# A change to a kernel

A Trainium2 kernel in raw Bass. Each change is traced through the code before it is run; then its result is given, and at the end why.

## The inputs

The reference program's inputs, by name, type and shape:

~~~text
x: float32 [128, 128, 256]
ctx_1024: float32 [128, 128, 256]
L0_xattn_ln1_g: float32 [256]
L0_xattn_ln1_b: float32 [256]
L0_xattn_ln2_g: float32 [256]
L0_xattn_ln2_b: float32 [256]
L0_xattn_ln3_g: float32 [256]
L0_xattn_ln3_b: float32 [256]
L0_xattn_a1_wq: float32 [256, 256]
L0_xattn_a1_wk: float32 [256, 256]
L0_xattn_a1_wv: float32 [256, 256]
L0_xattn_a1_wo: float32 [256, 256]
L0_xattn_a1_bo: float32 [256]
L0_xattn_a2_wq: float32 [256, 256]
L0_xattn_a2_wk: float32 [256, 256]
L0_xattn_a2_wv: float32 [256, 256]
L0_xattn_a2_wo: float32 [256, 256]
L0_xattn_a2_bo: float32 [256]
L0_xattn_ff_w1: float32 [256, 2048]
L0_xattn_ff_b1: float32 [2048]
L0_xattn_ff_w2: float32 [1024, 256]
L0_xattn_ff_b2: float32 [256]
L0_xattn_d_q1: float32 [1]
L0_xattn_d_k1: float32 [1]
L0_xattn_d_v1: float32 [1]
L0_xattn_d_w1: float32 [1]
L0_xattn_d_q2: float32 [1]
L0_xattn_d_k2: float32 [1]
L0_xattn_d_v2: float32 [1]
L0_xattn_d_w2: float32 [1]
~~~

## The kernel

This version passes the check below.

~~~python
from contextlib import ExitStack
import concourse.bass as bass
from concourse import mybir
F32, F32R, BF16, F16 = mybir.dt.float32, mybir.dt.float32r, mybir.dt.bfloat16, mybir.dt.float16
I8, U8, U16, I32 = mybir.dt.int8, mybir.dt.uint8, mybir.dt.uint16, mybir.dt.int32
ALU = mybir.AluOpType
ACT = mybir.ActivationFunctionType
AX = mybir.AxisListType
P = 128
NB, D, H = 128, 256, 16
DH = D // H
C = D // P
GS = 4
TOK = GS * P
NG = NB // GS
FF = 4 * D
FB = FF // P
EPS = 1e-5
SCALE = DH ** -0.5
FP16_1024 = 0x6400
STEPS = 16
LOOP = 10
ACT_SUMS = (2, 2, 2, 1, 1, 1, 0, 1, 0, 1, 0, 1, 0, 1, 2, 2)
JOBS = [
    [("ctxT", 0), ("ctxT", 1), ("down", 2), ("wo2", 2)],
    [("k2", 0), ("down", 3)],
    [("k2", 1), ("v2", 0), ("wo2", 3)],
    [("v2", 1)],
    [("ln2T", 0), ("ln2T", 1), ("wo1", 0)],
    [("ln3T", 0), ("ln3T", 1), ("q2", 0), ("q2", 1)],
    [("gate", 0), ("gate", 1)],
    [("wo1", 1), ("up", 0), ("up", 1), ("ln1T", 0), ("ln1T", 1)],
    [("q1", 0), ("gate", 2), ("gate", 3)],
    [("wo1", 2), ("up", 2), ("up", 3)],
    [("q1", 1), ("gate", 4), ("gate", 5)],
    [("wo1", 3), ("up", 4), ("up", 5)],
    [("k1", 0), ("gate", 6), ("gate", 7)],
    [("up", 6), ("up", 7), ("k1", 1)],
    [("v1", 0), ("down", 0), ("wo2", 0)],
    [("v1", 1), ("down", 1), ("wo2", 1)],
]
FIRST_FULL = 3
def group_of(kind, arg):
    if kind in ("ln1T", "q1", "k1", "v1"):
        return 1
    if kind == "wo1":
        return 0
    if kind in ("ctxT", "k2", "v2", "ln2T", "q2"):
        return -1
    if kind == "wo2":
        return -1 if arg < 2 else -2
    if kind == "down":
        return -2 if arg < 2 else -3
    return -2
class Iteration:
    def __init__(self, i, like):
        self.i, self.like = i, like
        self.jobs = {}
        for step in JOBS:
            for kind, arg in step:
                if 0 <= like + group_of(kind, arg) < NG:
                    self.jobs[kind, arg] = len(self.jobs)
    def has(self, offset):
        return 0 <= self.like + offset < NG
    def step_jobs(self, t):
        return [j for j in JOBS[t] if j in self.jobs]
    def jobs_before(self):
        first = min(self.like, FIRST_FULL)
        before = sum(len(Iteration(k, k).jobs) for k in range(-1, first))
        if self.like <= FIRST_FULL:
            return before
        full = len(Iteration(FIRST_FULL, FIRST_FULL).jobs)
        if self.like < NG - 1:
            return (self.i - FIRST_FULL) * full + before
        return (NG - 1 - FIRST_FULL) * full + before + sum(len(Iteration(k, k).jobs) for k in range(NG - 1, self.like))
    def job(self, kind, arg):
        return self.jobs_before() + self.jobs[kind, arg]
    def bank(self, kind, arg):
        return self.jobs[kind, arg] % 2
    def has_duo(self, t):
        return self.has(0) if t < STEPS // 2 else self.has(-1)
    def duo(self, t):
        if self.like == 0:
            return t
        if self.like == NG:
            return STEPS * (NG - 1) + t
        return self.i * STEPS + (t - STEPS // 2)
    def earlier(self):
        return Iteration(self.i - 1, self.like - 1)
    def ahead(self, t):
        return (self, t) if t < STEPS else (Iteration(self.i + 1, self.like + 1), t - STEPS)
    def back(self, t):
        return (self, t) if t >= 0 else (self.earlier(), t + STEPS)
def build(nc, a, out):
    ctx = ExitStack()
    with ctx:
        def sb(name, shape, dt):
            return ctx.enter_context(nc.sbuf_tensor(name, shape, dt))
        def sem(name):
            return ctx.enter_context(nc.semaphore(name))
        def split(name, shape):
            return sb(name + "_hi", shape, F32R), sb(name + "_lo", shape, F32R)
        W = {k: split(k, [P, C, D]) for k in ("q1", "k1", "v1", "q2", "k2", "v2")}
        W["w1"] = split("w1", [P, C, 2 * FF])
        WO = {k: sb(k, [P, C, D], F32) for k in ("wo1", "wo2")}
        W2 = sb("w2", [P, FB, D], F32)
        ln_g = sb("ln_g", [P, 3, C], F32)
        ln_b = sb("ln_b", [P, 3, C], F32)
        delta = sb("delta", [P, 8], F32)
        inv_delta = sb("inv_delta", [P, 8], F32)
        row_scale = sb("row_scale", [P, 6, C], F32)
        out_scale = sb("out_scale", [P, 2], F32)
        score_scale = sb("score_scale", [P, 2], F32)
        bias_row = sb("bias_row", [P, 3, D], F32)
        v1_bias = sb("v1_bias", [P, D], F32)
        qk_bias = sb("qk_bias", [P, 3, C], F32)
        ff_bias = sb("ff_bias", [P, 2 * FB], F32)
        half_parity = sb("half_parity", [P, 2], F32)
        ident_f = sb("ident_f", [P, P], F32)
        minus_1024 = sb("minus_1024", [P, P], BF16)
        minus_half = sb("minus_half", [P, GS], F32)
        xin = sb("xin", [P, GS, D], F32)
        xr = sb("xr", [P, GS, D], F32)
        xa = sb("xa", [P, GS, D], F32)
        xb2 = sb("xb2", [P, GS, D], F32)
        x2 = sb("x2", [P, GS, D], F32)
        xb3 = sb("xb3", [P, GS, D], F32)
        bn = sb("bn", [P, 3, GS, 6], F32)
        mv = sb("mv", [P, 3, GS, 2], F32)
        var_eps = sb("var_eps", [P, 3, GS], F32)
        rstd = sb("rstd", [P, 3, GS], F32)
        neg_mean = sb("neg_mean", [P, 3, GS], F32)
        offset = sb("offset", [P, 3, GS], F32)
        hq_hi, hq_lo = split("hq", [P, C, TOK])
        hf_hi, hf_lo = split("hf", [P, C, TOK])
        q8 = sb("q8", [P, 2, 2, TOK], I8)
        v8 = sb("v8", [P, 2, D], I8)
        qb = [sb(f"qb{s}", [P, C, TOK], BF16) for s in (1, 2)]
        km = [sb(f"km{s}", [P, C, 2, TOK], BF16) for s in (1, 2)]
        vp = [sb(f"vp{s}", [P, GS, 2, H // 2, 32], BF16) for s in (1, 2)]
        o = sb("o", [P, 2, C, P], F32)
        gelu = sb("gelu", [P, 4, TOK], F32)
        y = sb("y", [P, FB, TOK], F32)
        ex = sb("ex", [P, 2, 1024], F32)
        negmax = sb("negmax", [P, 2, 8], F32)
        shift = sb("shift", [P, 2, 8], F32)
        total = sb("total", [P, 2, 8], F32)
        inv_total = sb("inv_total", [P, 2, 8], F32)
        pn = sb("pn", [P, 2, 1024], U16)
        pt = sb("pt", [P, 2, 8, P], F16)
        S = ctx.enter_context(nc.psum_tensor("S", [P, 4, 512], F32))
        O = ctx.enter_context(nc.psum_tensor("O", [P, 512], F32))
        L = [ctx.enter_context(nc.psum_tensor(f"L{b}", [P, 512], F32)) for b in range(2)]
        par_in = sem("par_in"); w_in = sem("w_in"); const_done = sem("const_done"); const_pool = sem("const_pool")
        par_done = sem("par_done"); w_raw_used = sem("w_raw_used"); w_step = sem("w_step")
        x_in = sem("x_in"); ctx_in = sem("ctx_in"); xr_in = sem("xr_in"); out_done = sem("out_done")
        job_done = sem("job_done")
        emptied = [sem(f"emptied{b}") for b in range(2)]
        scores_done = sem("scores_done"); pv_done = sem("pv_done")
        max_done = sem("max_done"); shift_done = sem("shift_done"); exp_done = sem("exp_done")
        total_done = sem("total_done"); inv_done = sem("inv_done"); norm_done = sem("norm_done")
        pt_in = [sem(f"pt_in{r}") for r in range(2)]; o_done = sem("o_done")
        hi_done = {k: sem(f"{k}_hi") for k in ("ctxT", "ln1T", "ln2T", "ln3T")}
        bn_done = [sem(f"bn_done{s}") for s in (1, 2, 3)]
        mv_done = [sem(f"mv_done{s}") for s in (1, 2, 3)]
        eps_done = [sem(f"eps_done{s}") for s in (1, 2, 3)]
        rstd_done = [sem(f"rstd_done{s}") for s in (1, 2, 3)]
        norm_x = [sem(f"norm_x{s}") for s in (1, 2, 3)]
        qk_cast = [sem(f"qk_cast{s}") for s in (1, 2)]
        v_cast = [sem(f"v_cast{s}") for s in (1, 2)]
        xb1_done = sem("xb1_done"); xb2_done = sem("xb2_done")
        xb3_done = sem("xb3_done")
        w2_in = sem("w2_in")
        pool_waited = sem("pool_waited"); dve_waited = sem("dve_waited"); sp_waited = sem("sp_waited")
        x_v = a["x"].rearrange("(g b) s d -> g s b d", b=GS)
        ctx_v = a["ctx_1024"].rearrange("(g b) s d -> g s b d", b=GS)
        out_v = out.rearrange("(g b) s d -> g s b d", b=GS)
        def of_group(view, g):
            if isinstance(g, int):
                return view[g]
            return view[bass.ds(g, 1)].rearrange("o s b d -> (o s) b d")
        def wait(eng, s, value):
            if not isinstance(value, int) or value > 0:
                eng.wait_ge(s, value)
        def run(eng, body):
            for i in range(-1, FIRST_FULL):
                body(Iteration(i, i))
            with eng.Fori(FIRST_FULL, NG - 1) as i:
                body(Iteration(i, LOOP))
            for i in range(NG - 1, NG + 3):
                body(Iteration(i, i))
        def half_before(it):
            if it.like == LOOP:
                return (it.i - FIRST_FULL) * (len(it.jobs) // 2) + Iteration(FIRST_FULL, FIRST_FULL).jobs_before() // 2
            return it.jobs_before() // 2
        def wait_emptied(eng, it, kind, arg):
            eng.wait_ge(emptied[it.bank(kind, arg)], half_before(it) + it.jobs[kind, arg] // 2 + 1)
        def wait_bank(eng, it, kind, arg):
            wait(eng, emptied[it.bank(kind, arg)], half_before(it) + it.jobs[kind, arg] // 2)
        def wait_all_before(eng, it):
            for b in range(2):
                wait(eng, emptied[b], half_before(it))
        def wait_x2(eng, it):
            wait_emptied(eng, it, "wo2", 3)
            if it.bank("wo2", 2) != it.bank("wo2", 3):
                wait_emptied(eng, it, "wo2", 2)
        def unit(it, t):
            if it.like == 0:
                return t // 2
            if it.like == NG:
                return (STEPS * (NG - 1) + t) // 2
            return it.i * (STEPS // 2) + (t - STEPS // 2) // 2
        def wo_unit(it, kind, s):
            if kind == "wo1":
                return it, 2 * s
            return (it, 8 + 2 * s) if s < 2 else (it.earlier(), 8 + 2 * s)
        def cast_order(kind, arg):
            return {"q1": 0, "k1": 2, "k2": 0, "q2": 2}[kind] + arg
        block = ctx.enter_context(nc.Block())
        stage = ex[:, :, :].rearrange("p r n -> p (r n)")
        w_dram = {
            "q1": "a1_wq", "k1": "a1_wk", "v1": "a1_wv", "wo1": "a1_wo",
            "q2": "a2_wq", "k2": "a2_wk", "v2": "a2_wv", "wo2": "a2_wo",
        }
        PIECES = [["q1", "k1", "v1", "wo1"], ["q2", "k2", "v2", "wo2"], ["w1", 0], ["w1", 1]]
        @block.sync
        def _(sp):
            sp.sem_inc(out_done, 16)
            with nc.allow_non_contiguous_dma(reason="small parameters, once"):
                for s in range(3):
                    sp.dma_start(ln_g[:, s, :], a[f"ln{s + 1}_g"].rearrange("(c p) -> p c", p=P)).then_inc(par_in, 16)
                    sp.dma_start(ln_b[:, s, :], a[f"ln{s + 1}_b"].rearrange("(c p) -> p c", p=P)).then_inc(par_in, 16)
                for n, k in enumerate(("q1", "k1", "v1", "w1", "q2", "k2", "v2", "w2")):
                    sp.dma_start(delta[:, n:n + 1], a[f"d_{k}"].rearrange("(o n) -> o n", o=1).to_broadcast([P, 1])).then_inc(par_in, 16)
                for n, k in enumerate(("a1_bo", "a2_bo", "ff_b2")):
                    sp.dma_start(bias_row[:, n, :], a[k].rearrange("(o n) -> o n", o=1).to_broadcast([P, D])).then_inc(par_in, 16)
                sp.dma_start(ff_bias[:, :], a["ff_b1"].rearrange("(m p) -> p m", p=P)).then_inc(par_in, 16)
            for n, piece in enumerate(PIECES):
                wait(sp, w_step, n)
                if piece[0] == "w1":
                    sp.dma_start(stage, a["ff_w1"][piece[1] * P:(piece[1] + 1) * P, :]).then_inc(w_in, 64)
                else:
                    for j, k in enumerate(piece):
                        sp.dma_start(stage[:, j * C * D:(j + 1) * C * D].rearrange("p (c n) -> p c n", c=C),
                                     a[w_dram[k]].rearrange("(c p) n -> p c n", p=P)).then_inc(w_in, 16)
            sp.dma_start(W2[:, :, :], a["ff_w2"].rearrange("(f p) n -> p f n", p=P)).then_inc(w2_in, 16)
            def store(it, g, s):
                wait_emptied(sp, it, "down", 2 * s)
                sp.sem_inc(sp_waited, 1)
                wait_emptied(sp, it, "down", 2 * s + 1)
                sp.sem_inc(sp_waited, 1)
                sp.dma_start(of_group(out_v, g)[:, 2 * s:2 * s + 2, :], xb3[:, 2 * s:2 * s + 2, :]).then_inc(out_done, 16)
            def turn(it, t):
                n, r = it.duo(t), t % 2
                sp.wait_ge(norm_done, n + 1)
                sp.sem_inc(sp_waited, 1)
                wait(sp, pv_done, n - 1)
                sp.sem_inc(sp_waited, 1)
                sp.dma_start_transpose(pt[:, r, :, :], pn[:, r, :].bitcast(F16)).then_inc(pt_in[r], 16)
            def body(it):
                i = it.i
                for t in range(STEPS):
                    b, bt = it.back(t - 2)
                    if b.has_duo(bt):
                        turn(b, bt)
                    if t == 1 and it.earlier().has(-2):
                        store(it.earlier(), i - 3, 0)
                    if t == 1 and it.has(1):
                        wait(sp, job_done, it.job("ctxT", 1) + 1 if it.has(-1) else it.jobs_before())
                        sp.sem_inc(sp_waited, 1)
                        sp.dma_start(xin[:, :, :], of_group(x_v, i + 1)).then_inc(x_in, 16)
                    if t == 3 and it.has(-3):
                        store(it, i - 3, 1)
                    if t == 8 and it.has(0):
                        wait(sp, job_done, it.job("ln1T", 1) + 1 if it.has(1) else it.job("ctxT", 1) + 1)
                        sp.sem_inc(sp_waited, 1)
                        sp.dma_start(xin[:, :, :], of_group(ctx_v, i)).then_inc(ctx_in, 16)
                    if t == 13 and it.has(1):
                        if it.has(0):
                            wait_emptied(sp, it, "wo1", 3)
                            sp.sem_inc(sp_waited, 1)
                            wait_emptied(sp, it, "wo1", 2)
                        sp.sem_inc(sp_waited, 1)
                        sp.dma_start(xr[:, :, :], of_group(x_v, i + 1)).then_inc(xr_in, 16)
            run(sp, body)
            sp.wait_ge(out_done, NG * 2 * 16 + 16)
        @block.tensor
        def _(pe):
            bias_wide = gelu[:, 0, 0:C * P].rearrange("p (c n) -> p c n", c=C)
            pe.wait_ge(par_done, 1)
            for n, piece in enumerate(PIECES):
                pe.wait_ge(w_in, 64 * (n + 1))
                if piece[0] == "q1":
                    for j in range(2):
                        for m in range(C):
                            for c in range(C):
                                pe.matmul(L[0][:, j * C + m:j * C + m + 1],
                                          stage[:, (j * C + c) * D + m * P:(j * C + c) * D + (m + 1) * P],
                                          ln_b[:, 0, c:c + 1], start=c == 0, stop=c == C - 1)
                    for c in range(C):
                        last = pe.matmul(L[1][:, 0:D], bias_wide[:, c, :], stage[:, (2 * C + c) * D:(2 * C + c + 1) * D],
                                         start=c == 0, stop=c == C - 1)
                elif piece[0] == "q2":
                    for m in range(C):
                        for c in range(C):
                            last = pe.matmul(L[0][:, 2 * C + m:2 * C + m + 1], stage[:, c * D + m * P:c * D + (m + 1) * P],
                                             ln_b[:, 1, c:c + 1], start=c == 0, stop=c == C - 1)
                elif piece[0] == "w1":
                    c = piece[1]
                    for m in range(2 * FB):
                        last = pe.matmul(O[:, c * 2 * FB + m:c * 2 * FB + m + 1], stage[:, m * P:(m + 1) * P],
                                         ln_b[:, 2, c:c + 1], start=True, stop=True)
                last.then_inc(w_raw_used, 1)
            pe.wait_ge(w_step, len(PIECES))
            pe.wait_ge(w2_in, 16)
            def transposes(it, kind, c, src):
                for s in range(GS):
                    last = pe.transpose(L[it.bank(kind, c)][:, s * P:(s + 1) * P], src[:, s, c * P:(c + 1) * P], ident_f[:, :])
                last.then_inc(job_done, 1)
            def three_passes(dst, w, h, blocks, start_free=True):
                n = 0
                for c in range(blocks):
                    for x, y in ((0, 0), (0, 1), (1, 0)):
                        last = pe.matmul(dst, w(x, c), h(y, c), start=n == 0, stop=n == 3 * blocks - 1)
                        n += 1
                return last
            def feature_job(it, kind, arg, w, m, h):
                three_passes(L[it.bank(kind, arg)][:, :], lambda x, c: W[w][x][:, c, m * P:(m + 1) * P],
                             lambda y, c: h[y][:, c, :], C).then_inc(job_done, 1)
            def token_job(it, kind, arg, w, h, blocks):
                for s in range(2):
                    tok = slice((2 * arg + s) * P, (2 * arg + s + 1) * P)
                    last = three_passes(L[it.bank(kind, arg)][:, s * D:(s + 1) * D], lambda x, c: h[x][:, c, tok],
                                        lambda y, c: W[w][y][:, c, :], blocks)
                last.then_inc(job_done, 1)
            def whole_job(it, kind, arg, h, w, blocks):
                dst = L[it.bank(kind, arg)][:, 0:D]
                for c in range(blocks):
                    last = pe.matmul(dst, h(c), w(c), start=c == 0, stop=c == blocks - 1)
                last.then_inc(job_done, 1)
            hq, hf = (hq_hi, hq_lo), (hf_hi, hf_lo)
            def wait_transposed(it, kind, arg, source):
                for c in range(C):
                    if it.bank(source, c) != it.bank(kind, arg):
                        wait_emptied(pe, it, source, c)
            def job(it, kind, arg):
                i = it.i
                wait_bank(pe, it, kind, arg)
                if kind == "ctxT":
                    pe.wait_ge(ctx_in, (i - 1) * 16 + 16)
                    transposes(it, kind, arg, xin)
                elif kind == "ln1T":
                    pe.wait_ge(norm_x[0], i + 2)
                    transposes(it, kind, arg, xin)
                elif kind == "ln2T":
                    pe.wait_ge(norm_x[1], i)
                    transposes(it, kind, arg, xa)
                elif kind == "ln3T":
                    pe.wait_ge(norm_x[2], i - 1)
                    transposes(it, kind, arg, x2)
                elif kind in ("q1", "k1", "q2", "k2"):
                    wait_transposed(it, kind, arg, {"q1": "ln1T", "k1": "ln1T", "q2": "ln2T", "k2": "ctxT"}[kind])
                    feature_job(it, kind, arg, kind, arg, hq)
                elif kind in ("v1", "v2"):
                    wait_transposed(it, kind, arg, {"v1": "ln1T", "v2": "ctxT"}[kind])
                    token_job(it, kind, arg, kind, hq, C)
                elif kind in ("gate", "up"):
                    wait_transposed(it, kind, arg, "ln3T")
                    feature_job(it, kind, arg, "w1", arg + (FB if kind == "gate" else 0), hf)
                elif kind == "down":
                    if arg < 2:
                        wait_emptied(pe, it, "up", FB - 2)
                        wait_emptied(pe, it, "up", FB - 1)
                    tok = slice(arg * P, (arg + 1) * P)
                    whole_job(it, kind, arg, lambda c: y[:, c, tok], lambda c: W2[:, c, :], FB)
                else:
                    src, step = wo_unit(it, kind, arg)
                    pe.wait_ge(o_done, unit(src, step) + 1)
                    r = (step // 2) % 2
                    whole_job(it, kind, arg, lambda c: o[:, r, c, :], lambda c: WO[kind][:, c, :], C)
            def scores(it, t):
                n, att, s, hf_ = it.duo(t), t // 8, t // 2 % GS, t % 2
                wait(pe, exp_done, (n - 1) * 2)
                pe.wait_ge(qk_cast[att], (it.i - att + 1) * 4)
                for q in range(2):
                    p = 2 * hf_ + q
                    rows = slice(32 * p, 32 * p + 32)
                    for c in range(C):
                        last = pe.matmul(S[:, p, c * 256:(c + 1) * 256].rearrange("p (h k) -> p h k", h=2),
                                         qb[att][rows, c, s * P:(s + 1) * P], km[att][rows, c, :, s * P:(s + 1) * P],
                                         start=True, stop=True)
                last.then_inc(scores_done, 1)
            def pv(it, t):
                n, att, s, hf_, r = it.duo(t), t // 8, t // 2 % GS, t % 2, t % 2
                if hf_ == 0:
                    wait(pe, o_done, unit(it, t))
                    pe.wait_ge(v_cast[att], (it.i - att + 1) * 2)
                    for c in range(C):
                        for par in range(2):
                            pe.matmul(O[:, c * P:(c + 1) * P], vp[att][:, s, par, 4 * c:4 * c + 4, :].rearrange("p a n -> p (a n)"),
                                      minus_1024[:, :], start=(c, par) == (0, 0), stop=False, skip_group_check=True)
                pe.wait_ge(pt_in[r], (unit(it, t) + 1) * 16)
                for q in range(2):
                    p = 2 * hf_ + q
                    for c in range(C):
                        for par in range(2):
                            last = pe.matmul(O[32 * p:32 * p + 32, c * P:(c + 1) * P],
                                             vp[att][:, s, par, 4 * c + p, :], pt[:, r, 4 * q + 2 * c + par, :],
                                             start=False, stop=True, skip_group_check=True)
                last.then_inc(pv_done, 1)
            def body(it):
                for t in range(STEPS):
                    f, ft = it.ahead(t + 1)
                    if t % 2 == 0 and f.has_duo(ft):
                        scores(f, ft)
                    b, bt = it.back(t - 2)
                    jobs = it.step_jobs(t)
                    head = 0 if t % 2 == 0 and jobs and jobs[0][0][:2] == "wo" else 1
                    for j in jobs[:head]:
                        job(it, *j)
                    tail = 3 if jobs and jobs[0][0].endswith("T") else 2
                    for j in jobs[head:tail]:
                        job(it, *j)
                    f, ft = it.ahead(t + 2)
                    if t % 2 == 0 and f.has_duo(ft):
                        scores(f, ft)
                    for j in jobs[tail:]:
                        job(it, *j)
                    if b.has_duo(bt):
                        pv(b, bt)
            run(pe, body)
        @block.scalar
        def _(act):
            scale_reg = [act.alloc_register(f"score_scale{s}") for s in (1, 2)]
            act.wait_ge(par_done, 1)
            for s in range(2):
                act.reg_load(scale_reg[s], score_scale[0:1, s:s + 1].bitcast(I32))
            def exps(it, t, q):
                n, r, att = it.duo(t), t % 2, t // 8
                if q == 0:
                    act.wait_ge(shift_done, n + 1)
                    wait(act, norm_done, n - 1)
                for h in range(4 * q, 4 * q + 4):
                    kw = {"accum_out": total[:, r, h:h + 1]} if q >= 2 - ACT_SUMS[t] else {}
                    last = act.activation(ex[:, r, h * P:(h + 1) * P], S[:, 2 * r + q, (h % 4) * P:(h % 4 + 1) * P],
                                          ACT.Exp, bias=shift[:, r, h:h + 1], scale=scale_reg[att], **kw)
                last.then_inc(exp_done, 1)
            def o_out(it, t):
                act.wait_ge(pv_done, it.duo(t) + 1)
                act.activation(o[:, t // 2 % 2, :, :].rearrange("p c n -> p (c n)"), O[:, 0:C * P],
                               ACT.Copy).then_inc(o_done, 1)
            def job(it, kind, arg):
                i, bank = it.i, it.bank(kind, arg)
                if kind in ("ctxT", "ln1T", "ln2T", "ln3T"):
                    act.wait_ge(job_done, it.job(kind, arg) + 1)
                    dst = hf_hi if kind == "ln3T" else hq_hi
                    act.activation(dst[:, arg, :], L[bank][:, :], ACT.Copy).then_inc(hi_done[kind], 1)
                elif kind in ("q1", "k1", "q2", "k2"):
                    st = int(kind[1]) - 1
                    g = i + group_of(kind, arg)
                    k = cast_order(kind, arg)
                    act.wait_ge(job_done, it.job(kind, arg) + 1)
                    wait(act, qk_cast[st], g * 4 + k - 1)
                    col = {"q1": 0, "k1": 1, "q2": 2}.get(kind)
                    bias = 0.0 if col is None else qk_bias[:, col, arg:arg + 1]
                    act.activation(q8[:, st, k % 2, :], L[bank][:, :], ACT.Identity, bias=bias).then_inc(emptied[bank], 1)
                elif kind == "gate":
                    act.wait_ge(job_done, it.job(kind, arg) + 1)
                    act.activation(gelu[:, arg % 4, :], L[bank][:, :], ACT.Gelu,
                                   bias=ff_bias[:, FB + arg:FB + arg + 1]).then_inc(emptied[bank], 1)
            def ln_norm(st, x, g):
                act.wait_ge(rstd_done[st], g + 1)
                for s in range(GS):
                    last = act.activation(x[:, s, :], x[:, s, :], ACT.Identity, scale=rstd[:, st, s:s + 1],
                                          bias=offset[:, st, s:s + 1])
                last.then_inc(norm_x[st], 1)
            def layer_norms(it, t):
                i = it.i
                if t == 3 and it.has(-1):
                    act.wait_ge(xb2_done, i)
                    ln_norm(1, xa, i - 1)
                if t == 2 and it.has(1):
                    ln_norm(0, xin, i + 1)
                if t == 4 and it.has(-2):
                    act.wait_ge(xb3_done, i - 1)
                    ln_norm(2, x2, i - 2)
            def body(it):
                for t in range(STEPS):
                    jobs = it.step_jobs(t)
                    early = 2 if jobs and jobs[0][0].endswith("T") else 0
                    for q in range(2):
                        if it.has_duo(t):
                            exps(it, t, q)
                        if q == 0:
                            for j in jobs[:early]:
                                job(it, *j)
                    b, bt = it.back(t - 3)
                    if bt % 2 and b.has_duo(bt):
                        o_out(b, bt)
                    for j in jobs[early:]:
                        job(it, *j)
                    layer_norms(it, t)
            run(act, body)
        @block.vector
        def _(dve):
            done = [0]
            def chain(ins):
                ins.then_inc(const_done, 1)
                done[0] += 1
                dve.wait_ge(const_done, done[0])
            chain(dve.memset(half_parity[:, 0:1], 0.0))
            chain(dve.memset(half_parity[:, 1:2], 1.0))
            for p in range(4):
                chain(dve.memset(half_parity[32 * p:32 * p + DH, 0:1], 1.0))
                chain(dve.memset(half_parity[32 * p:32 * p + DH, 1:2], 0.0))
            chain(dve.memset(minus_1024[:, :], -1024.0))
            chain(dve.memset(minus_half[:, :], -0.5))
            for s in range(2):
                chain(dve.memset(vp[s][:, :, :, :, :], 0.0))
            dve.wait_ge(par_in, 16 * 18)
            bias_wide = gelu[:, 0, 0:C * P].rearrange("p (c n) -> p c n", c=C)
            chain(dve.tensor_copy(bias_wide, ln_b[:, 0, :].unsqueeze(2).to_broadcast([P, C, P])))
            chain(dve.reciprocal(inv_delta[:, :], delta[:, :]))
            for n, (stg, d) in enumerate(((0, 0), (0, 1), (0, 2), (1, 4))):
                chain(dve.tensor_scalar(row_scale[:, n, :], ln_g[:, stg, :], inv_delta[:, d:d + 1], None, ALU.mult))
            for n, d in ((4, 5), (5, 6)):
                chain(dve.tensor_copy(row_scale[:, n, :], inv_delta[:, d:d + 1].to_broadcast([P, C])))
            for s in range(2):
                chain(dve.tensor_tensor(out_scale[:, s:s + 1], delta[:, 4 * s + 3:4 * s + 4], delta[:, 4 * s + 2:4 * s + 3], ALU.mult))
                chain(dve.tensor_scalar(score_scale[:, s:s + 1], delta[:, 4 * s:4 * s + 1], delta[:, 4 * s + 1:4 * s + 2], SCALE,
                                        ALU.mult, ALU.mult))
            dve.wait_ge(const_pool, 2)
            dve.memset(pn[:, :, :], FP16_1024).then_inc(par_done, 1)
            def split_weight(name, src, sel, scale):
                hi, lo = W[name]
                for c, col in scale:
                    last = dve.tensor_scalar(src[:, c], src[:, c], col, None, ALU.mult)
                if scale:
                    chain(last)
                chain(dve.tensor_copy(sel(hi), src))
                return dve.tensor_tensor(sel(lo), src, sel(hi).bitcast(F32), ALU.subtract)
            used = 0
            for n, piece in enumerate(PIECES):
                dve.wait_ge(w_in, 64 * (n + 1))
                used += 1
                dve.wait_ge(w_raw_used, used)
                if n == 0:
                    chain(dve.tensor_scalar(v1_bias[:, :], L[1][:, 0:D], inv_delta[:, 2:3], None, ALU.mult))
                    for j in range(2):
                        chain(dve.tensor_scalar(qk_bias[:, j, :], L[0][:, j * C:(j + 1) * C], inv_delta[:, j:j + 1], None, ALU.mult))
                if n == 1:
                    chain(dve.tensor_scalar(qk_bias[:, 2, :], L[0][:, 2 * C:3 * C], inv_delta[:, 4:5], None, ALU.mult))
                if n == 3:
                    for c in range(C):
                        chain(dve.tensor_tensor(ff_bias[:, :], O[:, c * 2 * FB:(c + 1) * 2 * FB], ff_bias[:, :], ALU.add))
                if piece[0] == "w1":
                    c = piece[1]
                    last = split_weight("w1", stage.rearrange("p (c n) -> p c n", c=1), lambda x: x[:, c:c + 1, :],
                                 [(0, ln_g[:, 2, c:c + 1])])
                else:
                    for j, k in enumerate(piece):
                        src = stage[:, j * C * D:(j + 1) * C * D].rearrange("p (c n) -> p c n", c=C)
                        if k[0] == "w":
                            last = dve.tensor_scalar(WO[k][:, :, :], src, out_scale[:, n:n + 1], None, ALU.mult)
                        else:
                            rs = ("q1", "k1", "v1", "q2", "k2", "v2").index(k)
                            cols = [(c, row_scale[:, rs, c:c + 1]) for c in range(C)]
                            last = split_weight(k, src, lambda x: x[:, :, :], cols)
                last.then_inc(w_step, 1)
                dve.wait_ge(w_step, n + 1)
            def heads(ap):
                return ap.rearrange("p (h k) -> p h k", k=P)
            def row_max(it, t):
                n, r = it.duo(t), t % 2
                dve.wait_ge(scores_done, n + 1)
                wait(dve, exp_done, (n - 1) * 2)
                dve.tensor_reduce(negmax[:, r, :], heads(S[:, 2 * r:2 * r + 2, :].rearrange("p a n -> p (a n)")), AX.X, ALU.max,
                                  negate=True).then_inc(max_done, 1)
            def max_shift(it, t):
                n, r = it.duo(t), t % 2
                dve.wait_ge(max_done, n + 1)
                dve.tensor_scalar(shift[:, r, :], negmax[:, r, :], score_scale[:, t // 8:t // 8 + 1], None,
                                  ALU.mult).then_inc(shift_done, 1)
            def total_count(it, t):
                made = [k for k in range(STEPS) if ACT_SUMS[k] < 2]
                done = len([k for k in made if k <= t])
                half = len([k for k in made if k < STEPS // 2])
                if it.like == 0:
                    return done
                return it.i * len(made) - (len(made) - half) + done - (half if it.like == NG else 0)
            def row_sum(it, t):
                n, r = it.duo(t), t % 2
                dve.wait_ge(exp_done, (n + 1) * 2)
                m = 8 - 4 * ACT_SUMS[t]
                if m:
                    dve.tensor_reduce(total[:, r, 0:m], heads(ex[:, r, 0:m * P]), AX.X, ALU.add).then_inc(total_done, 1)
            def sum_inverse(it, t):
                n, r = it.duo(t), t % 2
                if ACT_SUMS[t] < 2:
                    dve.wait_ge(total_done, total_count(it, t))
                wait(dve, norm_done, n - 1)
                dve.reciprocal(inv_total[:, r, :], total[:, r, :]).then_inc(inv_done, 1)
            def cast(it, kind, arg):
                st = int(kind[1]) - 1
                k = cast_order(kind, arg)
                wait_emptied(dve, it, kind, arg)
                last_scores(it, st)
                src = q8[:, st, k % 2, :]
                if kind[0] == "q":
                    dve.tensor_copy(qb[st][:, arg, :], src).then_inc(qk_cast[st], 1)
                else:
                    dve.tensor_scalar(km[st][:, arg, 0, :], src, half_parity[:, 0:1], None, ALU.mult)
                    dve.tensor_scalar(km[st][:, arg, 1, :], src, half_parity[:, 1:2], None,
                                      ALU.mult).then_inc(qk_cast[st], 1)
            def job(it, kind, arg):
                i, bank = it.i, it.bank(kind, arg)
                g = i + group_of(kind, arg)
                if kind in ("ctxT", "ln1T", "ln2T", "ln3T"):
                    dve.wait_ge(job_done, it.job(kind, arg) + 1)
                    dve.wait_ge(hi_done[kind], g * C + arg + 1)
                    hi, lo = (hf_hi, hf_lo) if kind == "ln3T" else (hq_hi, hq_lo)
                    dve.tensor_tensor(lo[:, arg, :], L[bank][:, :], hi[:, arg, :].bitcast(F32),
                                      ALU.subtract).then_inc(emptied[bank], 1)
                elif kind in ("v1", "v2"):
                    st = int(kind[1]) - 1
                    dve.wait_ge(job_done, it.job(kind, arg) + 1)
                    wait(dve, v_cast[0], v_casts(it, st, arg, 0))
                    wait(dve, v_cast[1], v_casts(it, st, arg, 1))
                    src = L[bank][:, :].rearrange("p (s n) -> p s n", s=2)
                    if st == 0:
                        dve.tensor_tensor(v8[:, :, :], src, v1_bias[:, :].unsqueeze(1).to_broadcast([P, 2, D]),
                                          ALU.add).then_inc(emptied[bank], 1)
                    else:
                        dve.tensor_copy(v8[:, :, :], src).then_inc(emptied[bank], 1)
                    wait_emptied(dve, it, kind, arg)
                    last_products(it, st)
                    for par in range(2):
                        v_in = v8[:, :, :].rearrange("p s (a h d) -> p s a h d", h=2, d=DH)[:, :, :, par, :]
                        v_out = vp[st][:, 2 * arg:2 * arg + 2, par, :, par * DH:(par + 1) * DH]
                        last = dve.tensor_copy(v_out, v_in)
                    last.then_inc(v_cast[st], 1)
                elif kind == "wo1":
                    dve.wait_ge(job_done, it.job(kind, arg) + 1)
                    dve.wait_ge(xb1_done, g + 1)
                    dve.tensor_tensor(xa[:, arg, :], L[bank][:, 0:D], xr[:, arg, :], ALU.add).then_inc(emptied[bank], 1)
                elif kind == "wo2":
                    dve.wait_ge(job_done, it.job(kind, arg) + 1)
                    dve.wait_ge(xb2_done, g + 1)
                    dve.tensor_tensor(x2[:, arg, :], L[bank][:, 0:D], xb2[:, arg, :], ALU.add).then_inc(emptied[bank], 1)
                elif kind == "up":
                    dve.wait_ge(job_done, it.job(kind, arg) + 1)
                    wait_emptied(dve, it, "gate", arg)
                    dve.scalar_tensor_tensor(out=y[:, arg, :], in0=L[bank][:, :], scalar=ff_bias[:, arg:arg + 1],
                                             in1=gelu[:, arg % 4, :], op0=ALU.add, op1=ALU.mult).then_inc(emptied[bank], 1)
                elif kind == "down":
                    dve.wait_ge(job_done, it.job(kind, arg) + 1)
                    dve.wait_ge(xb3_done, g + 1)
                    dve.tensor_tensor(xb3[:, arg, :], L[bank][:, 0:D], xb3[:, arg, :], ALU.add).then_inc(emptied[bank], 1)
            def v_casts(it, st, arg, other):
                if other == st:
                    return (it.i + (1 if st == 0 else -1)) * 2 + arg
                if st == 0:
                    return it.i * 2 if it.has(-1) else 0
                return (it.i + 1) * 2 if it.has(0) else NG * 2
            def last_scores(it, st):
                if st == 0 and it.has(0):
                    dve.wait_ge(scores_done, it.duo(7) + 1)
                if st == 1 and it.earlier().has(-1):
                    dve.wait_ge(scores_done, it.earlier().duo(15) + 1)
            def last_products(it, st):
                if st == 0 and it.has(0):
                    dve.wait_ge(pv_done, it.duo(7) + 1)
                if st == 1 and it.earlier().has(-1):
                    dve.wait_ge(pv_done, it.earlier().duo(15) + 1)
            def ln_stats(it, st, x, g):
                for s in range(GS):
                    last = dve.bn_stats(bn[:, st, s, :], x[:, s, :])
                last.then_inc(bn_done[st], 1)
                dve.wait_ge(bn_done[st], g + 1)
                dve.sem_inc(dve_waited, 1)
                for s in range(GS):
                    last = dve.bn_aggr(mv[:, st, s, :], bn[:, st, s, :])
                last.then_inc(mv_done[st], 1)
            def late(it, t, kind, arg):
                jobs = it.step_jobs(t)
                n = len(jobs)
                while n > 0 and jobs[n - 1][0] in ("wo1", "wo2", "down") and jobs[n - 1] != ("wo2", 3):
                    n -= 1
                return (kind, arg) in jobs[n:]
            def layer_norms(it, t):
                i = it.i
                if t == 0 and it.has(-1):
                    wait_all_before(dve, it)
                    ln_stats(it, 1, xa, i - 1)
                if t == 2 and it.has(-2):
                    wait_x2(dve, it)
                    ln_stats(it, 2, x2, i - 2)
                if t == 1 and it.has(1):
                    dve.wait_ge(x_in, (i + 2) * 16)
                    ln_stats(it, 0, xin, i + 1)
            def body(it):
                for t in range(STEPS):
                    b1, t1 = it.back(t - 1)
                    if b1.has_duo(t1):
                        row_sum(b1, t1)
                    for j in b1.step_jobs(t1):
                        if late(b1, t1, *j):
                            job(b1, *j)
                    if b1.has_duo(t1):
                        sum_inverse(b1, t1)
                    f, ft = it.ahead(t + 1)
                    if f.has_duo(ft):
                        row_max(f, ft)
                    jobs = [j for j in it.step_jobs(t) if not late(it, t, *j)]
                    turns = 2 if jobs and jobs[0][0].endswith("T") else 0
                    if t % 2 and jobs and jobs[0][0] == "wo1":
                        turns = 1
                    for j in jobs[:turns]:
                        job(it, *j)
                    if f.has_duo(ft):
                        max_shift(f, ft)
                    for kind, arg in b1.step_jobs(t1):
                        if kind in ("q1", "k1", "q2", "k2"):
                            cast(b1, kind, arg)
                    for j in jobs[turns:]:
                        job(it, *j)
                    layer_norms(it, t)
            run(dve, body)
        @block.gpsimd
        def _(pool):
            pool.memset(ident_f[:, :], 0.0).then_inc(const_pool, 1)
            pool.wait_ge(const_pool, 1)
            pool.affine_select(out=ident_f[:, :], in_=ident_f[:, :], compare_op=ALU.not_equal, fill=1.0, base=0,
                               pattern=[[-1, P]], channel_multiplier=1).then_inc(const_pool, 1)
            pool.wait_ge(par_done, 1)
            def normalise(it, t):
                n, r, att = it.duo(t), t % 2, t // 8
                pool.wait_ge(inv_done, n + 1)
                wait(pool, pt_in[r], unit(it, t) * 16)
                pool.sem_inc(pool_waited, 1)
                low = pn[:, r, :].bitcast(U8).rearrange("p (h k b) -> p h k b", k=P, b=2)
                for h in range(8):
                    last = pool.tensor_scalar(low[:, h, :, 0], ex[:, r, h * P:(h + 1) * P],
                                              inv_total[:, r, h:h + 1], inv_delta[:, 4 * att + 3:4 * att + 4],
                                              ALU.mult, ALU.mult)
                last.then_inc(norm_done, 1)
            def ln_rstd(it, st, g):
                pool.wait_ge(mv_done[st], g + 1)
                wait(pool, norm_x[st], g)
                pool.sem_inc(pool_waited, 1)
                pool.tensor_scalar(neg_mean[:, st, :], mv[:, st, :, 0], -1.0, None, ALU.mult)
                pool.tensor_scalar(var_eps[:, st, :], mv[:, st, :, 1], EPS, None, ALU.add).then_inc(eps_done[st], 1)
                pool.wait_ge(eps_done[st], 2 * g + 1)
                pool.tensor_tensor(rstd[:, st, :], var_eps[:, st, :], minus_half[:, :], ALU.pow).then_inc(eps_done[st], 1)
                pool.wait_ge(eps_done[st], 2 * g + 2)
                pool.tensor_tensor(offset[:, st, :], neg_mean[:, st, :], rstd[:, st, :], ALU.mult).then_inc(rstd_done[st], 1)
            def with_bias(dst, src, n):
                return pool.tensor_tensor(dst[:, :, :], src[:, :, :], bias_row[:, n, :].unsqueeze(1).to_broadcast([P, GS, D]),
                                          ALU.add)
            def body(it):
                i = it.i
                for t in range(STEPS):
                    b1, t1 = it.back(t - 1)
                    if t == 0 and it.has(0):
                        pool.wait_ge(xr_in, (i + 1) * 16)
                        with_bias(xr, xr, 0).then_inc(xb1_done, 1)
                    if b1.has_duo(t1):
                        normalise(b1, t1)
                    if t == 1 and it.has(-1):
                        ln_rstd(it, 1, i - 1)
                    if t == 1 and it.has(1):
                        ln_rstd(it, 0, i + 1)
                    if t == 2 and it.has(-1):
                        if it.has(-2):
                            wait_x2(pool, it)
                        else:
                            wait_all_before(pool, it)
                        with_bias(xb2, xa, 1).then_inc(xb2_done, 1)
                    if t == 3 and it.has(-2):
                        ln_rstd(it, 2, i - 2)
                        wait_x2(pool, it)
                        pool.wait_ge(out_done, (i - 2) * 32 + 16)
                        with_bias(xb3, x2, 2).then_inc(xb3_done, 1)
            run(pool, body)
_INS = ["x", "ctx_1024", "ln1_g", "ln1_b", "ln2_g", "ln2_b", "ln3_g", "ln3_b", "a1_wq", "a1_wk", "a1_wv", "a1_wo", "a1_bo",
        "a2_wq", "a2_wk", "a2_wv", "a2_wo", "a2_bo", "ff_w1", "ff_b1", "ff_w2", "ff_b2",
        "d_q1", "d_k1", "d_v1", "d_w1", "d_q2", "d_k2", "d_v2", "d_w2"]
def kernel(**inputs):
    import numpy as np
    import concourse.bacc as bacc
    from concourse.bass_utils import run_bass_kernel_spmd
    nc = bacc.Bacc("TRN2", target_bir_lowering=False, num_devices=1)
    arrays, aps = {}, {}
    for name in _INS:
        full = name if name in ("x", "ctx_1024") else "L0_xattn_" + name
        arr = np.ascontiguousarray(inputs[full])
        arrays["in_" + name] = arr
        aps[name] = nc.dram_tensor("in_" + name, arr.shape, mybir.dt.from_np(arr.dtype), kind="ExternalInput").ap()
    out = nc.dram_tensor("out", (NB, P, D), F32, kind="ExternalOutput").ap()
    build(nc, aps, out)
    return run_bass_kernel_spmd(nc, [arrays], core_ids=[0]).results[0]["out"]
~~~

## The check

Each version is built for the chip and then run in the instruction-level simulator with its race detector on. The run must end, and the outputs must be finite and agree with the reference within bounds. A version can fail by a data race, a semaphore race, a deadlock, NaN or inf, wrong values, a read of memory that it has not written, or a refusal by the build. The simulator fills memory that was never written with NaN and refuses most reads of bytes that still belong to an earlier tile. The race detector takes semaphore waits and drains, with what follows from them, as order. Queue order serves between TensorE's matmuls and transposes, except in the row-tile case below; on another engine it does not order a compute instruction's write after an earlier compute instruction's read, whatever the distance. It also counts as data races, when nothing orders them, two engines on one PSUM bank and 32-partition quadrant, reads included; two matmuls from different row tiles of one tiling mode into one bank and quadrant; and two Pool instructions in which different Q7 cores both read or both write the same 16 partitions, the cores being counted from each operand's start partition. A wait on an engine's compute instruction covers its earlier compute instructions. Most reads of SBUF or PSUM bytes last written under another tensor's name are refused, padding included.

## Change 1, to the kernel above

~~~diff
--- before.py
+++ after.py
@@ -17,9 +17,9 @@
 FB = FF // P
 EPS = 1e-5
 SCALE = DH ** -0.5
-FP16_1024 = 0x6400
 STEPS = 16
 LOOP = 10
+NL = 3
 ACT_SUMS = (2, 2, 2, 1, 1, 1, 0, 1, 0, 1, 0, 1, 0, 1, 2, 2)
 JOBS = [
     [("ctxT", 0), ("ctxT", 1), ("down", 2), ("wo2", 2)],
@@ -76,7 +76,7 @@
     def job(self, kind, arg):
         return self.jobs_before() + self.jobs[kind, arg]
     def bank(self, kind, arg):
-        return self.jobs[kind, arg] % 2
+        return self.jobs[kind, arg] % NL
     def has_duo(self, t):
         return self.has(0) if t < STEPS // 2 else self.has(-1)
     def duo(self, t):
@@ -117,7 +117,6 @@
         ff_bias = sb("ff_bias", [P, 2 * FB], F32)
         half_parity = sb("half_parity", [P, 2], F32)
         ident_f = sb("ident_f", [P, P], F32)
-        minus_1024 = sb("minus_1024", [P, P], BF16)
         minus_half = sb("minus_half", [P, GS], F32)
         xin = sb("xin", [P, GS, D], F32)
         xr = sb("xr", [P, GS, D], F32)
@@ -150,12 +149,12 @@
         pt = sb("pt", [P, 2, 8, P], F16)
         S = ctx.enter_context(nc.psum_tensor("S", [P, 4, 512], F32))
         O = ctx.enter_context(nc.psum_tensor("O", [P, 512], F32))
-        L = [ctx.enter_context(nc.psum_tensor(f"L{b}", [P, 512], F32)) for b in range(2)]
+        L = [ctx.enter_context(nc.psum_tensor(f"L{b}", [P, 512], F32)) for b in range(NL)]
         par_in = sem("par_in"); w_in = sem("w_in"); const_done = sem("const_done"); const_pool = sem("const_pool")
         par_done = sem("par_done"); w_raw_used = sem("w_raw_used"); w_step = sem("w_step")
         x_in = sem("x_in"); ctx_in = sem("ctx_in"); xr_in = sem("xr_in"); out_done = sem("out_done")
         job_done = sem("job_done")
-        emptied = [sem(f"emptied{b}") for b in range(2)]
+        emptied = [sem(f"emptied{b}") for b in range(NL)]
         scores_done = sem("scores_done"); pv_done = sem("pv_done")
         max_done = sem("max_done"); shift_done = sem("shift_done"); exp_done = sem("exp_done")
         total_done = sem("total_done"); inv_done = sem("inv_done"); norm_done = sem("norm_done")
@@ -189,17 +188,26 @@
                 body(Iteration(i, LOOP))
             for i in range(NG - 1, NG + 3):
                 body(Iteration(i, i))
-        def half_before(it):
-            if it.like == LOOP:
-                return (it.i - FIRST_FULL) * (len(it.jobs) // 2) + Iteration(FIRST_FULL, FIRST_FULL).jobs_before() // 2
-            return it.jobs_before() // 2
+        def uses(it, b):
+            return (len(it.jobs) - b + NL - 1) // NL
+        def used_before(it, b):
+            first = min(it.like, FIRST_FULL)
+            before = sum(uses(Iteration(k, k), b) for k in range(-1, first))
+            if it.like <= FIRST_FULL:
+                return before
+            full = uses(Iteration(FIRST_FULL, FIRST_FULL), b)
+            if it.like < NG - 1:
+                return (it.i - FIRST_FULL) * full + before
+            return (NG - 1 - FIRST_FULL) * full + before + sum(uses(Iteration(k, k), b) for k in range(NG - 1, it.like))
         def wait_emptied(eng, it, kind, arg):
-            eng.wait_ge(emptied[it.bank(kind, arg)], half_before(it) + it.jobs[kind, arg] // 2 + 1)
+            b = it.bank(kind, arg)
+            eng.wait_ge(emptied[b], used_before(it, b) + it.jobs[kind, arg] // NL + 1)
         def wait_bank(eng, it, kind, arg):
-            wait(eng, emptied[it.bank(kind, arg)], half_before(it) + it.jobs[kind, arg] // 2)
+            b = it.bank(kind, arg)
+            wait(eng, emptied[b], used_before(it, b) + it.jobs[kind, arg] // NL)
         def wait_all_before(eng, it):
-            for b in range(2):
-                wait(eng, emptied[b], half_before(it))
+            for b in range(NL):
+                wait(eng, emptied[b], used_before(it, b))
         def wait_x2(eng, it):
             wait_emptied(eng, it, "wo2", 3)
             if it.bank("wo2", 2) != it.bank("wo2", 3):
@@ -395,10 +403,6 @@
                 if hf_ == 0:
                     wait(pe, o_done, unit(it, t))
                     pe.wait_ge(v_cast[att], (it.i - att + 1) * 2)
-                    for c in range(C):
-                        for par in range(2):
-                            pe.matmul(O[:, c * P:(c + 1) * P], vp[att][:, s, par, 4 * c:4 * c + 4, :].rearrange("p a n -> p (a n)"),
-                                      minus_1024[:, :], start=(c, par) == (0, 0), stop=False, skip_group_check=True)
                 pe.wait_ge(pt_in[r], (unit(it, t) + 1) * 16)
                 for q in range(2):
                     p = 2 * hf_ + q
@@ -406,7 +410,7 @@
                         for par in range(2):
                             last = pe.matmul(O[32 * p:32 * p + 32, c * P:(c + 1) * P],
                                              vp[att][:, s, par, 4 * c + p, :], pt[:, r, 4 * q + 2 * c + par, :],
-                                             start=False, stop=True, skip_group_check=True)
+                                             start=par == 0, stop=par == 1, skip_group_check=True)
                 last.then_inc(pv_done, 1)
             def body(it):
                 for t in range(STEPS):
@@ -448,7 +452,7 @@
             def o_out(it, t):
                 act.wait_ge(pv_done, it.duo(t) + 1)
                 act.activation(o[:, t // 2 % 2, :, :].rearrange("p c n -> p (c n)"), O[:, 0:C * P],
-                               ACT.Copy).then_inc(o_done, 1)
+                               ACT.Copy, scale=2.0 ** 24).then_inc(o_done, 1)
             def job(it, kind, arg):
                 i, bank = it.i, it.bank(kind, arg)
                 if kind in ("ctxT", "ln1T", "ln2T", "ln3T"):
@@ -513,7 +517,6 @@
             for p in range(4):
                 chain(dve.memset(half_parity[32 * p:32 * p + DH, 0:1], 1.0))
                 chain(dve.memset(half_parity[32 * p:32 * p + DH, 1:2], 0.0))
-            chain(dve.memset(minus_1024[:, :], -1024.0))
             chain(dve.memset(minus_half[:, :], -0.5))
             for s in range(2):
                 chain(dve.memset(vp[s][:, :, :, :, :], 0.0))
@@ -530,7 +533,7 @@
                 chain(dve.tensor_scalar(score_scale[:, s:s + 1], delta[:, 4 * s:4 * s + 1], delta[:, 4 * s + 1:4 * s + 2], SCALE,
                                         ALU.mult, ALU.mult))
             dve.wait_ge(const_pool, 2)
-            dve.memset(pn[:, :, :], FP16_1024).then_inc(par_done, 1)
+            dve.memset(pn[:, :, :], 0).then_inc(par_done, 1)
             def split_weight(name, src, sel, scale):
                 hi, lo = W[name]
                 for c, col in scale:
~~~

### Trace

1. The hunks in order.
- Constants: `FP16_1024` goes, `NL = 3` comes.
- `bank()` becomes index % 3.
- SBUF buffer `minus_1024` is dropped (256 bytes per partition).
- `L` and `emptied` grow from two entries to three.
- `half_before` becomes `uses`/`used_before`, which feed `wait_emptied`, `wait_bank` and `wait_all_before`.
- `pv` loses the four -1024 matmuls on `O`; its flags become `start=par == 0, stop=par == 1`.
- `o_out` gets `scale=2.0 ** 24`.
- The memset of `minus_1024` goes.
- `pn` is filled with 0 instead of 0x6400.

2. Space and names. PSUM holds S (4 banks), O (1) and L (3). That is 8 banks of 2 KiB, exactly the 16 KiB per partition. SBUF shrinks. Both removed names had their only uses in the removed or changed lines. `L[2]` is first written by a job with `start` set (or a transpose) before ACT or DVE reads it. One more semaphore fits. Closed.

3. Job numbering. The step lengths 4,2,3,1,3,4,2,5,3,3,3,3,3,3,3,3 total 48, so each bank has 16 uses in a full iteration. Iteration -1 has only ln1T, q1, k1, v1: 8 jobs. `uses` gives (8+2)//3=3, (7+2)//3=3, (6+2)//3=2, which matches indices 0,3,6 / 1,4,7 / 2,5. Iteration 34 has down 2 and 3: `uses` gives 1, 1, (2-2+2)//3=0. Both ends are right.

4. `used_before` in the loop. For like=10 it is (i-3)*16 + before, where before sums iterations -1..2. At i=3 it is before; at i=30 it is 27*16 + before. `it.earlier()` has like 9 and i-1, giving (i-4)*16 + before, correct for `store`. From like 3, earlier is like 2 and takes the first return. At like 31 it is 28*16 + before, and iterations 3..30 are 28 full ones. From 32 on, the sum over k from 31 adds the partial ones. Counts close.

5. Can a different increment meet a wait on `emptied[b]`? ACT increments it for q, k and gate, DVE for the rest. `wait_bank` makes PE wait for used_before + idx//3, that is every earlier use of that bank, before the matmul whose `job_done` lets the next drainer run. So the increments on one bank are totally ordered, across iterations too, since an index below 3 waits for `used_before(it, b)`. The same line keeps PE from writing a bank still being drained. For transposes DVE reads after `hi_done`, so ACT and DVE do not meet in the bank. Closed.

6. Does anything lean on the old depth of two? PE at job n now knows only that jobs up to n-3 are drained. The sensitive buffer is `gelu[:, arg % 4, :]`: ACT writes it on `job_done` alone while DVE's `up` may be reading. Full iteration: up0=20, up1=21, up2=28, up3=29, gate4=31, gate5=32, gate6=37, gate7=38. Before gate4, PE has waited through 28; before gate6, through 34. All cover their reader. Iteration 33: up0=8, up1=9, gate4=14 (covers through 11), up2=12, gate6=18 (through 15), gate7=19 with up3=13. Closed by `wait_bank`.

7. `hq_hi`: ACT overwrites it for ln2T (10) after DVE read it for ctxT (0,1). Are those reads done? `wait_transposed` on k2 waits the bank that differs. k2_0 is 4, bank 1: ctxT0 in bank 0 is waited, ctxT1 in bank 1 is covered by `wait_bank`. With three banks the test `!=` adds every bank not already covered. q2 (15,16) does the same for ln2T before ln1T (22,23), and gates for `hf`. Closed.

8. Group-wide waits. wo2_2=3 is bank 0, wo2_3=8 is bank 2, so `wait_x2` waits both; wo2_0 and wo2_1 are earlier DVE instructions and are covered. `wait_all_before` now loops over three banks, and DVE has run the late down1 and wo2_1 of the step before, so it does not wait on its own later work. `down` waits up6 and up7, covering DVE's earlier ups. SP's stores wait both down jobs. `xr` is refilled after wo1_3 and wo1_2. `q8`, `v8`, `xb2`, `xb3` are guarded by `qk_cast`, `v_cast`, `wait_x2`, `out_done`, not by depth. No new cycle: bank waits are looser, and the engine orders are unchanged.

9. The new flags in `pv`. hf_=0 writes partitions 0-63 and hf_=1 writes 64-127 of `O`. For one p: c=0 par 0 starts, par 1 adds; then c=1 par 0 starts. The Trainium skill (PSUM page) says a start clears the bits of the bank in the quadrants written, not the data. Does this damage c=0? Its par 1 has already been issued, nothing more adds to it, and its data stays. c=1 par 1 then finds its own bits set and adds. Other p are other quadrants. Each region is freshly started, so nothing stale is added. All contract over 128 partitions, so no pair of row tiles arises.

10. Removed block. Its waits `o_done` and `v_cast` remain at hf_=0, so ACT's read of `O` precedes the overwrite, and the casts precede the reads of `vp`. The zero halves of `vp` come from the chained memset before `par_done`. Both waits hold hf_=1 by queue position. The WAR on `vp` stays with `pv_done`.

11. Values. Before, a halfword 0x6400+u was 1024+u, less 1024. Now it is 0x00uu, an fp16 subnormal u·2^-24; multiplied by `scale=2.0 ** 24` that gives u. Fp32 sums in PSUM of u·v·2^-24 are normal numbers with integers below 2^24, hence exact. par 0 gives columns 0-15, par 1 columns 16-31, and the zeros of the other half add nothing. Is the high byte ever other than 0? `normalise` writes only byte 0 of each pair, and 0 is little-endian safe in the high byte. Would TensorE flush subnormals? Then attention would vanish and values would be wrong; the Trainium skill does not say it flushes them, and an fp32 evaluation keeps them. This is residual risk.

12. `ACT.Copy` with an immediate scale: the Trainium skill (ScalarE page) gives func(scale*in+bias) and names multiplying by a constant as work for this engine. Legal, reading PSUM into fp32 SBUF. The scale is exact.

13. Weighing. No fault was found in counts, banks or flags. The riskiest new access is ACT's gate4/gate6 write into `gelu` behind a deeper bank ring, closed by `wait_bank` at n-3; the riskiest value is the fp16 subnormal operand. The forecast is that the version passes, with wrong values through flushed subnormals as the chief alternative.

Verdict before the run: it passes the check (chance of passing: 88 in 100).

### Result

The version deadlocked.

~~~text
DeadlockException: Deadlock detected!
simulate(): machine quiescent with 6 timeline(s) still parked — deadlock:
  Core 0: ACT waits for PE, PE waits for ACT.
  The program has branches, so an instruction said to be still to come may never run.
  Core 0: ACT is stuck at I-4688 (Activation, kernel.py:461): job_done (Sem111) is 90 and must be >= 91. PE I-2101 (Matmult, kernel.py:326) would add 1, but comes 4 instructions after I-8653, where PE is stuck; 149 more instructions would add to it.
  Core 0: PE is stuck at I-8653 (FusedRegOps, just before kernel.py:326): emptied0 (Sem112) is 30 and must be >= 31. ACT I-4748 (Activation, kernel.py:470) would add 1, but comes 36 instructions after I-4688, where ACT is stuck; 50 more instructions would add to it.
  Core 0: SP is stuck at I-361 (EventSemaphore, just before kernel.py:279): job_done (Sem111) is 90 and must be >= 92. PE I-2101 (Matmult, kernel.py:326) would add 1, but comes 4 instructions after I-8653, where PE is stuck; 149 more instructions would add to it.
  Core 0: DVE is stuck at I-8687 (FusedRegOps, just before kernel.py:625): job_done (Sem111) is 90 and must be >= 91. PE I-2101 (Matmult, kernel.py:326) would add 1, but comes 4 instructions after I-8653, where PE is stuck; 149 more instructions would add to it.
  Core 0: PL is stuck at I-8700 (FusedRegOps, just before kernel.py:746): inv_done (Sem121) is 40 and must be >= 41. DVE I-6342 (Reciprocal, kernel.py:605) adds 1 on each pass of its loop, and DVE is stuck in that loop at I-8687; 40 more instructions would add to it.
~~~

## Trying a fix

PE needs `emptied0` at 31 and has 30; ACT and DVE wait for `job_done` 91, job 90, the loop's first `ctxT`. Iterations -1 to 2 have 8, 12, 24 and 46 jobs. Iteration 2's last job, `wo2` 1, has index 45, so PE fills bank 0. DVE drains it late, in the loop, through `it.earlier()` with like 9, whose 48 jobs include `down` 2 and 3: index 47, bank 2. DVE thus reads `L[2]` and increments `emptied[2]`. Modulo 2 hid this shift of two; `% NL` exposes it. SP's `store` of `down` 0 likewise names bank 1 for bank 2. A repair needs one bank per global job number. A phase in `bank` and `uses` supplies it; special-casing the late drain would miss `store`.

~~~diff
--- before.py
+++ after.py
@@ -77,5 +77,7 @@
         return self.jobs_before() + self.jobs[kind, arg]
     def bank(self, kind, arg):
-        return self.jobs[kind, arg] % NL
+        return (self.phase() + self.jobs[kind, arg]) % NL
+    def phase(self):
+        return Iteration(self.like, self.like).jobs_before() % NL
     def has_duo(self, t):
         return self.has(0) if t < STEPS // 2 else self.has(-1)
@@ -190,5 +192,5 @@
                 body(Iteration(i, i))
         def uses(it, b):
-            return (len(it.jobs) - b + NL - 1) // NL
+            return (len(it.jobs) - (b - it.phase()) % NL + NL - 1) // NL
         def used_before(it, b):
             first = min(it.like, FIRST_FULL)
~~~

Iteration 2 starts at job 44, phase 2, so `wo2` 1 gets bank 2 under both views, and `down` 0 gets bank 1 with count 29 under both. Each bank has 30 uses before the loop and 16 per pass; 90 and 48 are multiples of 3, so the loop's phase stays 0. Within an iteration, index // NL remains the earlier uses. The new count is small risk; the fp16 subnormals and the later iterations, not yet run, weigh more. Chance of passing: 87 in 100.

The patched version passed the check.

The run confirms the cause: with a phase in `bank` and `uses`, the loop's first pass no longer deadlocks, and the values, fp16 subnormals included, are within bounds in the simulator; the patched version was not run on a chip. The patch cures the fault, adds no order beyond the ring's own waits and keeps the three banks, the removal of the matmuls and the scale. The try's sentence that a repair needs one bank per global job number is too strong: the two views of a carried-over job need only agree. Unrolling iteration 3 before the loop, with `FIRST_FULL = 4`, would also give both views one bank, since iteration 3 and like 9 both have 48 jobs (not run).

## Why change 1 failed

The code's rule is that whoever fills, drains or waits for a job must compute one bank for it, whatever shape its `Iteration` has. Before the change `% 2` kept that, since the two missing `down` jobs shift an index by an even number. A chip would be harmed: its PE would wait on the same count, and `("down", 1)` is also drained from `L[1]` instead of `L[2]` (consequence not run).

The trace in hindsight. Step 4 went wrong: "From like 3, earlier is like 2 and takes the first return." `body` never gets like 3, because `run` passes `Iteration(i, LOOP)` from i=3, so earlier is like 9. The step's "correct for `store`" is false at i=3 too: for bank 1 the formula gives 30-16=14, while 3+4+8=15 uses really precede iteration 2. Step 3 checked the two ends but never counted iteration 2; its 46 jobs are not congruent to 48 modulo 3.

Step 5 took for granted that the drainer names PE's bank. Step 8 said DVE "has run the late down1 and wo2_1" and found no new cycle, without computing their banks: PE has 2 and 0, DVE has 1 and 2. Its claim that "SP's stores wait both down jobs" fails there too. At i=3 the wait for `("down", 1)` becomes `emptied[1]` at 30, which `("v1", 1)` can already satisfy. The store is still ordered after that drain, because SP's `turn` just before it waits on `norm_done`, which follows DVE's `sum_inverse`, issued after the late jobs.

The subnormal operand of step 11 also stands in the patched version, which passed, so the simulator accepts it; the chip stays unsettled.

To carry over. When a ring's modulus or its job list changes and slots come from an index within an iteration, compute each carried-over job's slot on both sides of a rolled loop's entry and exit, using the exact object each engine builds. A dropped pair of jobs preserves a slot modulo 2 but not modulo 3.
